# A change to a kernel

A Trainium2 kernel in raw Bass. Each change is traced through the code before it is run; then its result is given, and at the end why.

## The inputs

From the reference program:

~~~python
kernel_name = 'mk_adaln_ffn_d2_seqx_r4_fa6ca3'
~~~

The reference program's inputs, by name, type and shape:

~~~text
x: float32 [4, 512, 512]
cond_2048: float32 [4, 512]
L0_cond_W_ih: float32 [512, 1536]
L0_cond_W_hh: float32 [512, 1536]
L0_cond_b_ih: float32 [1536]
L0_cond_b_hh: float32 [1536]
L0_ffn_weight: float32 [512, 512]
L0_ffn_lora_A: float32 [8, 16, 512]
L0_ffn_lora_B: float32 [8, 512, 16]
L0_ffn_router_w: float32 [8, 512]
L1_ffn_gate_w: float32 [8, 512]
L1_ffn_gate_b: float32 [8]
L1_ffn_w1: float32 [8, 1024, 512]
L1_ffn_b1: float32 [8, 1024]
L1_ffn_w2: float32 [8, 512, 512]
L1_ffn_b2: float32 [8, 512]
~~~

## The kernel

This version passes the check below. Parts that the changes do not touch are left out, as marked.

~~~python
import numpy as np
import concourse.bass as bass
from concourse import mybir
from contextlib import ExitStack
F32 = mybir.dt.float32
F16 = mybir.dt.float16
I32 = mybir.dt.int32
U32 = mybir.dt.uint32
AX = mybir.AxisListType.X
ACT = mybir.ActivationFunctionType
ALU = mybir.AluOpType
B, T, D = 4, 512, 512
P = 128
K = D // P
# ... lines 15 to 19 left out
RANK = 16
HALF = (K * 2 * D + K * D) // 2
UPW = K * 2 * D
WIDTH = 1024
PER = 5
CUTS = tuple(HALF * i // PER for i in range(PER + 1))
GIB = G3 * N
LORA_SCALE = 32.0 / RANK
GROUP = 3
AS, WS = 16.0, 64.0
PS = AS * WS
FT = P
FB = T // FT
FN = B * FT
NT = (2 * FN + E * (P - 1)) // P
SLOT = 6
HEAD = 29
# ... lines 37 to 39 left out
PICKED, LAST_RING = 2, 4
# ... lines 41 to 52 left out
PARTS = ((0, 0), (1, 0), (0, 1))
UP = [(half, k, w, a) for half in range(2) for k in range(K) for w, a in PARTS + ((None, None),) * (k == K - 1)]
DOWN = [(k, w, a) for k in range(K) for w, a in PARTS]
UP_HALF = DOWN + [(None, None, None)]
LOW = [(k, w, a) for k in range(K) for w, a in PARTS]
GI = [(k, w, a) for k in range(K) for w, a in PARTS]
BASE = [(o, k, w, a) for o in range(K) for k in range(K) for w, a in PARTS]
SAMPLE = [(b, k, w, a) for k in range(K) for b in (0, 1) for w, a in PARTS] + \
         [(b, k, w, a) for b in (2, 3) for k in range(K) for w, a in PARTS]
BASE_CUT = {2: (0, 8), 3: (8, 16), 4: (16, 24), 5: (24, 26), 6: (26, 34), 7: (34, 38), 8: (38, 43), 9: (43, 48)}
SAMPLE_CUT = {12: (0, 6), 13: (6, 12), 14: (12, 18), 16: (18, 25), 17: (25, 30), 18: (30, 36), 19: (36, 42),
              20: (42, 48)}
UP_CUT = {-1: (0, 5), 0: (5, 12), 1: (12, 19), 2: (19, 26)}
# ... lines 66 to 71 stand in the diff
GRID_START = (4, 26, 50, 82)
GRID_DVE = {s + at: (b, j) for b, s in enumerate(GRID_START) for j, at in enumerate((0, 1, 4, 8, 12, 16))}
GRID_ABS = {s + 2 + 4 * k: (b, k) for b, s in enumerate(GRID_START) for k in range(K)}
# ... lines 75 to 105 left out
    for v, (first, n) in WINDOW.items():
# ... lines 107 to 115 left out
def adaln_ffn_kernel(nc, x, h0, grid, w_ih, w_hh, b_ih, b_hh, w_base, lora_a, lora_b, w_router,
# ... lines 117 to 123 left out
    with ctx:
        def sb(name, shape, dt):
            return ctx.enter_context(nc.sbuf_tensor(name, shape, dt))
# ... lines 127 to 133 left out
        wbase = sb("wbase", [P, 2, K, D], F16)
        wlr = sb("wlr", [P, 2, K, RW], F16)
        wlb = sb("wlb", [P, 2, D], F16)
# ... lines 137 to 139 left out
        hxs = sb("hxs", [P, 2, 2, K, B, FT], F16)
        xr = sb("xr", [P, K, B, FT], F32)
        x1 = sb("x1", [P, K, B, FT], F32)
        x1s = sb("x1s", [P, 2, K, B, FT], F16)
# ... lines 144 to 148 left out
        idt = sb("idt", [P, P], F32)
        id16 = sb("id16", [P, P], F16)
        tri = sb("tri", [P, P], F16)
        ones = sb("ones", [P, P], F16)
# ... lines 153 to 179 left out
        both = sb("both", [P, B, E], F16)
# ... lines 181 to 184 left out
        first = sb("first", [P, E], F32)
# ... lines 186 to 192 left out
        upto = sb("upto", [P, 2 * E, E], F32)
        eid_f = sb("eid_f", [P, 2 * E], F32)
        eid = sb("eid", [P, 2 * E], I32)
# ... lines 196 to 201 stand in the diff
        equal = tail[:, PICKED * B * P:(PICKED + 2) * B * P].rearrange("p (b c n) -> p b c n", b=B, c=2)
        tail32 = wbase[:, 1].rearrange("p k n -> p (k n)").bitcast(F32)
        count, in_tile = tail32[:, 0:P], tail32[:, P:P + PICKED * 2 * B].rearrange("p (j b c) -> p j b c", j=PICKED, b=B)
        ring_w = [wm[:, 0], wm[:, 1],
                  whh[:, :, :, :].rearrange("p w k n -> p (w k n)").rearrange("p (a b n) -> p a b n", a=2, b=2),
                  gi[:, :, :, :, :].rearrange("p a m b t -> p (a m b t)").bitcast(F16).rearrange(
# ... lines 208 to 252 left out
        axw = sig.rearrange("p (b e r) -> p b e r", b=B, e=E)
        axs = unit(4).rearrange("p (a n) -> p a n", a=2)
        got = [[xr_f[:, b * D:(b + 1) * D], x1s_f32[:, b * D:(b + 1) * D]] for b in range(B)]
        bank_g = [pb(f"bank_g{i}") for i in range(2)]
# ... lines 257 to 262 stand in the diff
        bank_glu, bank_lin, bank_down = bank[0:3]
        bank_xt = bank[3][:, :].bitcast(F16).rearrange("p (a k n) -> p a k n", a=2, k=K)
        bank_yt = half_l[0]
        p_low = [bk[:, 0:2 * RW].rearrange("p (b c) -> p b c", c=RW) for bk in bank_l]
        p_log, p_rank = (bank_l[1][:, i * B * E:(i + 1) * B * E].rearrange("p (b e) -> p b e", e=E) for i in range(2))
        p_count = bank_l[1][:, 2 * B * E:(2 * B + 1) * E]
        p_gw = bank_l[1][:, 2 * P:2 * P + B * K * E].rearrange("p (b k e) -> p b k e", b=B, k=K)
# ... lines 270 to 283 left out
        names = """
            const_in bias_in gate_bias_in h0_in bias_row_in b2_in mix_zero l0_in x_in grid_in block_in row_stored zeroed rows_zero
            setup_dve zero_set const_set warm wih_hi whh_hi b2_hi b1_mm b1_hi l0_hi wih_split whh_split b1_split b2_split l0_split moe_lo moe_hi
            bias_zero bi_sum bi_ready bias_hi bias_row h_hi h_new h_ready gates_mm now_in rz_pre n_pre rz_done n_done gru_chain h_kept
            x_hi x_split gi_mm gi_done grid_chain grid_a grid_r grid_hi
            gmt_mm gmt_out gw_mm gw_hi gw_split
            low_mm top_diff top_prob route_chain axw_done axt_mm mix_done mix_mm mix_out ax_hi ax_lo l0_mm x1_done x1_hi x1_lo
# ... lines 291 to 297 stand in the diff
        stored = [sem("stored_a"), sem("stored_b")]
        gi_stored = [sem("gi_stored_a"), sem("gi_stored_b")]
        gi_in = [sem("gi_in_a"), sem("gi_in_b")]
# ... lines 301 to 306 left out
        whh_in = [sem(f"whh_in_{gate}") for gate in "rzn"]
# ... lines 308 to 325 left out
        def _(sp):
# ... lines 327 to 348 left out
            def load_half(n, part):
                lo, hi = part * HALF // 2, (part + 1) * HALF // 2
# ... lines 351 to 444 left out
            def load_rows(f, j):
                if f or j > 1:
                    sp.wait_ge(S["xt_mm"], f * NT + max(j - 1, 0))
                sp.dma_start(xg[j % 2], x_rows[j * P:(j + 1) * P]).then_inc(rows_in[j % 2], 16)
            def store_y(f, j):
                sp.wait_ge(S["d_out"], f * NT + j + 2)
                sp.dma_start(y_rows[j * P:(j + 1) * P], yo[j % 2]).then_inc(y_stored[j % 2], 16)
            def gi_load(q, half, part):
                m = slice(part * G3 // 3, (part + 1) * G3 // 3)
                sp.dma_start(gi[:, half, m], gates_in[q].rearrange("p (m b t) -> p m b t", b=B, t=TB)[:, m]
                             ).then_inc(gi_in[half], 16)
            def load_block(f, q):
# ... lines 457 to 464 left out
                sp.dma_start(xr[:, :, :, q * TB:(q + 1) * TB], x[2 * f + q].rearrange("p k (b t) -> p k b t", b=B)
                             ).then_inc(S["block_in"], 16)
            def store_out(f, q):
                sp.wait_ge(S["final_done"], (f + 1) * B)
                sp.dma_start(out[2 * f + q].rearrange("p k (b t) -> p k b t", b=B), x1[:, :, :, q * TB:(q + 1) * TB]
                             ).then_inc(S["out_stored"], 16)
            def store_last(f):
                for b in range(B):
                    sp.wait_ge(S["final_done"], f * B + b + 1)
                    for q in range(2):
                        sp.dma_start(out[2 * f + q, :, :, b * TB:(b + 1) * TB], x1[:, :, b, q * TB:(q + 1) * TB]
                                     ).then_inc(S["out_stored"], 16)
# ... lines 477 to 508 left out
            for f in range(FB - 1):
                for s in range(20):
                    sp.wait_ge(S["h_ready"], (f + 1) * FT + s + 1)
                    load_head(f, s)
                for j in range(NT):
                    for u in range(SLOT):
                        sp.wait_ge(S["h_ready"], (f + 1) * FT + HEAD + j * SLOT + u + 1)
# ... lines 516 to 519 left out
            sp.wait_ge(S["h_ready"], FB * FT + 1)
# ... lines 521 to 529 left out
            sp.wait_ge(S["scattered"], FB * B * 2 * 16)
# ... lines 531 to 544 left out
            sp.wait_ge(S["out_stored"], 16 * 2 * (FB - 1 + B))
        @block.tensor
        def _(pe):
            mm = nc.tensor.matmul
# ... lines 549 to 571 left out
            def gi_piece(v, m, j):
                k, w, a = GI[j]
                if j == 0 and v * G3 + m >= len(bank):
                    pe.wait_ge(S["gi_done"], v * G3 + (m + 1 - len(bank)))
# ... lines 576 to 582 left out
            def low(f, half):
                for c in range(2):
                    for j, (k, w, a) in enumerate(LOW):
                        i = mm(p_low[half][:, c], hxs[:, f % 2, a, k, half * 2 + c], wlr[:, w, k],
                               start=(j == 0), stop=(j == len(LOW) - 1))
                i.then_inc(S["low_mm"], 1)
            def base(f, lo, hi):
                for o, k, w, a in BASE[lo:hi]:
# ... lines 591 to 596 stand in the diff
                           start=False, stop=(a == 1), skip_group_check=True)
                i.then_inc(S["l0_mm"], 1)
            def sample(f, lo, hi):
                for b, k, w, a in SAMPLE[lo:hi]:
                    if (b, w, a) == (0, 0, 0):
                        pe.wait_ge(S["x1_lo"], f * K + k + 1)
                    i = mm(bank[b][:, :], x1s[:, a, k, b], gm[:, w, b, k],
                           start=(k == 0 and w == 0 and a == 0), stop=(k == K - 1 and a == 1), skip_group_check=True)
                    if k == K - 1 and a == 1:
                        i.then_inc(S["sample_mm"], 1)
            def sub_hi(f, b):
                pe.wait_ge(S["x2_hi"], f * B + b + 1)
                mm(bank[b][:, :], neg16[:, :], x2s[b][:, 0], start=False, stop=True, skip_group_check=True
                   ).then_inc(S["x2_sub"], 1)
            def gate(f, b):
                if b == 0:
                    pe.wait_ge(S["x1_lo"], (f + 1) * K)
                for j, (k, w, a) in enumerate(LOW):
                    i = mm(p_log[:, b], x1s[:, a, k, b], gws[:, w, b, k], start=(j == 0), stop=(j == len(LOW) - 1))
                i.then_inc(S["gate_mm"], 1)
            def rank(f):
                pe.wait_ge(S["pick_done"], f + 1)
                for b in range(B):
                    for c in range(b + 1):
                        mm(p_rank[:, b], (tri if c == b else ones)[:, :], both[:, c], start=(c == 0), stop=(c == b))
                for c in range(B):
                    i = mm(p_count, ones[:, :], both[:, c], start=(c == 0), stop=(c == B - 1))
                i.then_inc(S["rank_mm"], 1)
            def head(s, f):
                if s == 0:
                    pe.wait_ge(S["h_kept"], (f + 1) * FT + 1)
# ... lines 628 to 630 left out
                if s == 2:
                    if f:
                        pe.wait_ge(S["final_done"], f * B)
                    else:
                        pe.wait_ge(S["gi_done"], NV * G3)
                if s == 5:
                    pe.wait_ge(S["axw_done"], f * 2 + 2)
# ... lines 638 to 640 left out
                    i.then_inc(S["axt_mm"], 1)
                if 7 <= s < 7 + K:
                    if s == 7:
                        pe.wait_ge(S["ax_lo"], f + 1)
# ... lines 645 to 647 left out
                if s == 15:
                    for b in range(B):
                        gate(f, b)
                if s == 17:
                    sub_hi(f, 0)
                    sub_hi(f, 1)
                if s == 18:
                    rank(f)
                if s in (19, 21):
# ... lines 657 to 670 stand in the diff
                    i = nc.tensor.transpose(half_l[0][0:RANKS, 0, b], mix[:, b], id16[:, :])
                i.then_inc(S["mix_mm"], 1)
            def turn_held(i):
                pe.wait_ge(S["held_split"], i + 1)
# ... lines 675 to 677 left out
                r.then_inc(S["held_mm"], 1)
            def add_held(f, i, b):
                if i == 0:
                    if b > 1:
                        pe.wait_ge(S["half_done"], b - 1)
                    mm(added[b][:, :], held_zero, held_t[0][:, 0].rearrange("p b n -> p (b n)"), start=True, stop=False,
                       skip_group_check=True)
                pe.wait_ge(S["held_lo"], i + 1)
# ... lines 686 to 689 left out
                if i == HELD - 1:
                    r.then_inc(S["held_mm"], 1)
            def turn_back(f, b, banks):
                pe.wait_ge(S["mix_out"], f + 1)
                pe.wait_ge(S["combined"], f * B + b + 1)
                for k in range(K):
                    nc.tensor.transpose(banks[b][:, k * P:(k + 1) * P], got[b][0][:, k * P:(k + 1) * P], idt[:, :])
                    r = mm(banks[b][:, k * P:(k + 1) * P], b2w[:, k * P:(k + 1) * P], mixt[:, b],
                           start=False, stop=True, skip_group_check=True)
                r.then_inc(S["back_mm"], 1)
            def last_end(f):
                pe.wait_ge(S["held_out"], HELD)
# ... lines 702 to 705 left out
                for b in range(2):
                    turn_back(f, b, turned)
# ... lines 708 to 710 left out
                turn_back(f, 2, turned)
                add_held(f, 1, 1)
                turn_back(f, 3, turned)
# ... lines 714 to 722 stand in the diff
                                   start=(b == 0), stop=(b == B - 1))
                i.then_inc(S["xt_mm"], 1)
            def keep_busy(f, s):
                if s == min(IDLE):
                    pe.wait_ge(S["slots_done"], f + 1)
                for _ in range(IDLE.get(s, 0)):
                    mm(bank_l[1][:, :], id16[:, :], gm[:, 0, 0, 0], start=True, stop=True, skip_group_check=True)
            def turn_rows(f, h, par):
                if f == FB - 1 and 2 * h + par < PICKED:
                    pick_rows(f, 2 * h + par)
                    return
                pe.wait_ge(rows_in[par], 16 * (uses(f, h, par) + int(f < FB - 1)))
                for a in range(2):
                    for k in range(K):
                        i = nc.tensor.transpose(bank_xt[:, a, k], xg[par][:, a * D + k * P:a * D + (k + 1) * P], id16[:, :])
                i.then_inc(S["xt_mm"], 1)
            def up(f, h, par, u):
                j = 2 * h + par
                if u < 0:
                    pe.wait_ge(S["xt_out"], f * NT + j + 1)
                    pe.wait_ge(up_in[j % ring(f)], 16 * (K + 1) * loads(f, j))
                    pe.wait_ge(S["y_done"], f * NT + j)
                for n in range(*UP_CUT[u]):
                    half, c = n // len(UP_HALF), n % len(UP_HALF)
                    k, w, a = UP_HALF[c]
                    bk = (bank_glu, bank_lin)[half]
                    if k is None:
                        mm(bk[:, :], ones_as[:, :], ring_b[j % ring(f)][:, half * D:(half + 1) * D],
                           start=False, stop=True).then_inc(S["up_mm"], 1)
                    else:
                        at = k * 2 * D + half * D
                        mm(bk[:, :], xgt[:, a, k], weights(f, j)[:, at // HALF, w, up_at(at)], start=(c == 0), stop=False)
# ... lines 755 to 760 left out
            def down(f, h, par, u):
                j = 2 * h + par
                if u == 3:
                    pe.wait_ge(S["yt_out"], f * NT + j + 1)
                    pe.wait_ge(down_in[j % ring(f)], 32 * loads(f, j))
                    if f == FB - 1 and j > NT - HELD:
                        pe.wait_ge(S["held_lo"], j - (NT - HELD))
                    else:
                        pe.wait_ge(S["d_out"], f * NT + j + 1)
                for n in range(*DOWN_CUT[u]):
                    k, w, a = DOWN[n]
                    i = mm(bank_down[:, :], yt[:, a, k], weights(f, j)[:, 1, w, up_at(UPW + k * D)],
                           start=(n == 0), stop=(n == len(DOWN) - 1))
                    if n == len(DOWN) - 1:
                        i.then_inc(S["down_mm"], 1)
# ... lines 776 to 781 stand in the diff
                    down(f, *before(h, par), u)
                if u == 5 and first:
                    up(f, *after(h, par), -1)
                    turn_y(f, h, par)
                if u == 5 and not first:
                    turn_y(f, h, par)
                    if more:
                        up(f, *after(h, par), -1)
                if u == 5 and f == FB - 1 and 2 * h + par in HELD_TURN:
                    turn_held(HELD_TURN.index(2 * h + par))
            def last_down(f, i):
# ... lines 793 to 809 stand in the diff
                for it in range(ODD - 1):
                    for par in (1, 0):
                        for u in range(SLOT):
                            step(it * 2 * SLOT + (HEAD + SLOT + (1 - par) * SLOT + u))
                            slot(f, it + (1 - par), par, u)
                for j in (NT - 2, NT - 1):
                    for u in range(SLOT):
                        step(HEAD + j * SLOT + u)
                        slot(f, j // 2, j % 2, u, more=j + 1 < NT)
                if not gru_on:
                    last_end(f)
# ... lines 821 to 828 stand in the diff
                if b or j:
                    pe.wait_ge(S["gmt_out"], b * K + j)
                for a in range(2):
# ... lines 832 to 875 left out
        def _(act):
            def run(dst, src, func, **kw):
                return nc.scalar.activation(dst, src, func, **kw)
# ... lines 879 to 884 left out
            def gru_rz(t):
                act.wait_ge(S["rz_pre"], t + 1)
                run(r_new.rearrange("p a o -> p (a o)"), pre[:, :, :].rearrange("p m b -> p (m b)"),
                    ACT.Sigmoid, scale=1 / PS).then_inc(S["rz_done"], 1)
            def gru_n(t):
                act.wait_ge(S["n_pre"], t + 1)
                run(seq_h[:, :, 0:1], n_new, ACT.Tanh, scale=1 / PS).then_inc(S["n_done"], 1)
# ... lines 892 to 896 left out
            def gi_out(v, m):
# ... lines 898 to 902 left out
                run(gi[:, 1 if 1 < v < 6 else 0, m, :, b],
                    bank[m % len(bank)][:, 0:B * n].rearrange("p (b t) -> p b t", b=B), ACT.Identity, bias=bi[:, m:m + 1]).then_inc(S["gi_done"], 1)
            def x_hi(v):
# ... lines 906 to 908 left out
                run(xs[x_of(v) % 2][:, 0], xv, ACT.Copy, scale=AS).then_inc(S["x_hi"], 1)
            def moe_hi(c):
# ... lines 911 to 915 left out
                lo, hi = CUTS[c % PER:c % PER + 2]
                run(wm[:, 1, q % 2, 0, lo:hi], wm32[0][:, q % 2 * HALF + lo:q % 2 * HALF + hi],
                    ACT.Copy, scale=WS).then_inc(S["moe_hi"], 1)
            def grid_abs(b, k):
                act.wait_ge(S["grid_chain"], b * GRID_CHAIN + 2)
                run(g_a, g_t, ACT.Abs, scale=-1.0, bias=iotf[:, k:k + 1]).then_inc(S["grid_a"], 1)
            def grid_hat(b, k):
# ... lines 923 to 927 left out
                run(g_r, g_a, ACT.Relu, scale=-WS, bias=ws_col[:, 0:1]).then_inc(S["grid_r"], 1)
                act.wait_ge(S["grid_r"], i + 1)
                run(gm[:, 0, b, k], g_r, ACT.Copy).then_inc(S["grid_hi"], 1)
            def grid_out(b, j):
# ... lines 932 to 934 left out
                run(gmt[j], half_l[0], ACT.Copy).then_inc(S["gmt_out"], 1)
            def l0_hi(q):
# ... lines 937 to 940 left out
                if q == 2:
                    run(wlr[:, 0, :, 0:P], stage_l0[:, 0:D].rearrange("p (k n) -> p k n", k=K), ACT.Copy, scale=WS)
                    run(wlb[:, 0], stage_l0[:, D:2 * D], ACT.Copy, scale=WS).then_inc(S["l0_hi"], 1)
# ... lines 944 to 947 left out
            def prelude(s):
# ... lines 949 to 953 left out
                if s == B2_AT:
                    act.wait_ge(S["bias_in"], 16 * 3)
                    run(b2_rows[:, 0], b2f, ACT.Copy).then_inc(S["b2_hi"], 1)
# ... lines 957 to 969 left out
                if s == GW_HI:
                    act.wait_ge(S["gw_mm"], B * K)
                    run(gws[:, 0], p_gw, ACT.Copy, scale=1 / WS).then_inc(S["gw_hi"], 1)
                if s + 1 in L0_AT:
                    l0_hi(L0_AT.index(s + 1))
                if s == B1_AT + 1:
                    act.wait_ge(S["b1_mm"], 1)
                    run(b1_rows[:, 0], bank_l[1][0:2 * K * E, 0:P], ACT.Copy, scale=WS).then_inc(S["b1_hi"], 1)
            def head(s, f):
                if s in (3, 17):
# ... lines 980 to 986 stand in the diff
                    act.wait_ge(S["x1_done"], f * K + s - 7)
                    run(x1s[:, 0, s - 8], x1[:, s - 8], ACT.Copy, scale=AS).then_inc(S["x1_hi"], 1)
                if s == 16:
                    x2_hi(f, 0)
                    x2_hi(f, 1)
                if s == 17:
                    x2_lo(f, 0)
# ... lines 994 to 996 left out
                if s in (19, 21):
                    x2_lo(f, (s - 15) // 2)
                if s == 24 and f < FB - 1:
                    mix_out(f)
                if s == HEAD - 2:
# ... lines 1002 to 1009 stand in the diff
            def y_held(f, i):
                act.wait_ge(S["down_mm"], f * NT + NT - HELD + i + 1)
                run(held_y[i][:, 0].rearrange("p b n -> p (b n)"), bank_down[:, :], ACT.Copy, scale=AS / PS
                    ).then_inc(S["held_hi"], 1)
            def held_out(i):
                act.wait_ge(S["held_mm"], i + 1)
                run(held_t[i], held_ps[i], ACT.Copy).then_inc(S["held_out"], 1)
            def last_end(f):
                def scaled(b):
                    act.wait_ge(gathered[b], (f + 1) * 32)
                    run(got[b][0], got[b][0], ACT.Copy, scale=kept_p[:, b, 0:1]).then_inc(S["scaled"], 1)
# ... lines 1021 to 1025 left out
            def x2_hi(f, b):
                act.wait_ge(S["sample_mm"], f * B + b + 1)
                run(x2s[b][:, 0], bank[b][:, :], ACT.Copy, scale=1 / WS).then_inc(S["x2_hi"], 1)
            def x2_lo(f, b):
# ... lines 1030 to 1040 stand in the diff
                act.wait_ge(y_stored[par], 16 * (uses(f, h, par) + 1))
                run(yo[par], bank_down[:, :], ACT.Copy, scale=1 / PS).then_inc(S["d_out"], 1)
            def slot(f, h, par, u, first=False, more=True):
                j = 2 * h + par
# ... lines 1045 to 1050 stand in the diff
                if u == 4:
                    act.wait_ge(S["y_done"], f * NT + j + 1)
                    run(ys[:, 0], yf, ACT.Copy).then_inc(S["y_hi"], 1)
                if u == 5:
                    if f == FB - 1 and j - 1 == NT - HELD:
                        y_held(f, 0)
                    elif not first:
                        down_out(f, *before(h, par))
                    act.wait_ge(S["yt_mm"], f * NT + j + 1)
                    run(yt, bank_yt, ACT.Copy).then_inc(S["yt_out"], 1)
                    if f == FB - 1 and j in HELD_TURN:
                        held_out(HELD_TURN.index(j))
            def end(f, i):
                if i == 1:
                    down_out(f, NT // 2, 0)
                if 4 <= i < 4 + B:
                    b = i - 4
                    act.wait_ge(gathered[b], (f + 1) * 32)
                    run(got[b][0], got[b][0], ACT.Copy, scale=tpr[:, 1, b, 0:1]).then_inc(S["scaled"], 1)
# ... lines 1070 to 1102 left out
            def wih_hi(c):
                act.wait_ge(wih_in[c], 16)
                run(wih_part(wih[:, 0].rearrange("p k n -> p (k n)"), c), wih_part(wm32[0], c), ACT.Copy,
                    scale=WS).then_inc(S["wih_hi"], 1)
            def whh_hi(q):
                act.wait_ge(whh_in[q], 16)
                run(part_of(whh[:, 0].rearrange("p k n -> p (k n)"), q), part_of(wm32[1], q), ACT.Copy,
                    scale=WS).then_inc(S["whh_hi"], 1)
# ... lines 1111 to 1125 left out
            run(bias_n[0:2 * 32], bias_f, ACT.Copy, scale=WS).then_inc(S["bias_hi"], 1)
# ... lines 1127 to 1146 left out
        def _(dve):
            V = nc.vector
            tt_, ts_, stt_ = V.tensor_tensor, V.tensor_scalar, V.scalar_tensor_tensor
            def gru(t):
                n = [0]
                def link(i):
                    n[0] += 1
                    i.then_inc(S["gru_chain"], 1)
                    dve.wait_ge(S["gru_chain"], t * GRU_CHAIN + n[0])
# ... lines 1156 to 1158 left out
                V.tensor_reduce(pre[:, :, :], terms, AX, ALU.add).then_inc(S["rz_pre"], 1)
# ... lines 1160 to 1172 left out
                dve.wait_ge(S["h_kept"], t + 1)
                V.tensor_copy(hs_hi, early_hi)
                dve.wait_ge(S["h_new"], t + 1)
                tt_(hs_lo, hh[:, :, 1], early_hi, ALU.subtract).then_inc(S["h_ready"], 1)
# ... lines 1177 to 1182 left out
            def moe_lo(c):
                q = c // PER
                lo, hi = CUTS[c % PER:c % PER + 2]
                dve.wait_ge(S["moe_hi"], c + 1)
                stt_(wm[:, 1, q % 2, 1, lo:hi], wm32[0][:, q % 2 * HALF + lo:q % 2 * HALF + hi],
                     WS, wm[:, 1, q % 2, 0, lo:hi], ALU.mult, ALU.subtract).then_inc(S["moe_lo"], 1)
# ... lines 1189 to 1219 left out
            def prelude(s):
# ... lines 1221 to 1231 left out
                if s == B2_AT + 1:
                    dve.wait_ge(S["b2_hi"], 1)
                    tt_(b2_rows[:, 1], b2f, b2_rows[:, 0], ALU.subtract).then_inc(S["b2_split"], 1)
# ... lines 1235 to 1240 left out
                if s == GW_HI + 1:
                    dve.wait_ge(S["gw_hi"], 1)
                    stt_(gws[:, 1], p_gw, 1 / WS, gws[:, 0], ALU.mult, ALU.subtract).then_inc(S["gw_split"], 1)
# ... lines 1244 to 1246 left out
                if s in L0_LO:
                    q, half = L0_LO[s]
# ... lines 1249 to 1251 left out
            def link(i):
                linked[0] += 1
                i.then_inc(S["route_chain"], 1)
                dve.wait_ge(S["route_chain"], linked[0])
# ... lines 1256 to 1266 left out
            def route_b():
                for b in range(B):
                    i = V.max_index(tix[:, b], top[:, b], lg[:, b])
                tt_(tdf[:, :, 0:1], top[:, :, 0:1], top[:, :, 1:2], ALU.subtract)
                tt_(tdf[:, :, 1:2], top[:, :, 1:2], top[:, :, 0:1], ALU.subtract).then_inc(S["top_diff"], 1)
                link(i)
                link(V.tensor_copy(tif[:, :, :], tix[:, :, 0:2]))
# ... lines 1274 to 1279 stand in the diff
                if s in (2, 16):
                    route_b()
                if s == 3:
                    route_c()
                    dve.wait_ge(S["top_prob"], f * 2 + 1)
                    link(tt_(tw[:, :, :, :], pick[:, :, :, :], tpr[:, 0].unsqueeze(3).to_broadcast([P, B, 2, E]), ALU.mult))
                    link(tt_(dense[:, :, :], tw[:, :, 0], tw[:, :, 1], ALU.add))
                if s == 4:
                    for q in range(2):
# ... lines 1289 to 1312 stand in the diff
                if s == 18:
                    dve.wait_ge(S["rank_mm"], f + 1)
                    link(tt_(over[:, :, :], p_count.unsqueeze(2).to_broadcast([P, E, K]),
                             full[:, :].unsqueeze(1).to_broadcast([P, E, K]), ALU.is_gt))
                    tt_(place[:, :, :], p_rank, own_at[:, :].unsqueeze(1).to_broadcast([P, B, E]), ALU.add)
                    link(V.tensor_reduce(tiles[:, :], over[:, :, :], AX, ALU.add))
                    link(V.tensor_tensor_scan(last[:, :], ones[:, 0:E], tiles[:, :], 0.0, ALU.mult, ALU.add))
                    link(tt_(first[:, :], last[:, :], tiles[:, :], ALU.subtract))
                if s == 19:
                    link(stt_(beyond[:, :], first[:, :], float(P), over_at[:, :], ALU.mult, ALU.add))
                    link(stt_(past[:, :, :], p_rank, float(P), beyond[:, :].unsqueeze(1).to_broadcast([P, B, E]),
                              ALU.is_ge, ALU.mult))
                    link(tt_(place[:, :, :], place[:, :, :], past[:, :, :], ALU.add))
                    link(tt_(tw[:, :, :, :], pick[:, :, :, :], place[:, :, :].unsqueeze(2).to_broadcast([P, B, 2, E]),
                             ALU.mult))
# ... lines 1328 to 1334 stand in the diff
                                 in_tile[:, j].unsqueeze(3).to_broadcast([P, B, 2, P]), ALU.is_equal))
                        tt_(hot[:, j], equal[:, :, 0], equal[:, :, 1], ALU.add).then_inc(S["hot_done"], 1)
                        dve.wait_ge(S["hot_done"], j + 1)
                if s == 21:
                    link(tt_(upto[:, :, :], last[:, :].unsqueeze(1).to_broadcast([P, 2 * E, E]),
                             iott[:, :].unsqueeze(2).to_broadcast([P, 2 * E, E]), ALU.is_le))
                    link(V.tensor_reduce(eid_f[:, :], upto[:, :, :], AX, ALU.add))
# ... lines 1342 to 1346 left out
                if s == 23:
# ... lines 1348 to 1351 left out
                    tt_(parts[:, :, 2], dense[:, :, :], parts[:, :, 0], ALU.subtract).then_inc(S["mix_done"], 1)
            def slot(f, h, par, u):
                j = 2 * h + par
                if u == 2:
                    dve.wait_ge(S["up_mm"], 2 * (f * NT + j) + 2)
                    dve.wait_ge(S["sig_done"], f * NT + j + 1)
                    tt_(sig, bank_lin[:, :], sig, ALU.mult).then_inc(S["lin_done"], 1)
                if u == 3:
                    dve.wait_ge(S["lin_done"], f * NT + j + 1)
                    stt_(yf, bank_glu[:, :], AS / (PS * PS), sig, ALU.mult, ALU.mult).then_inc(S["y_done"], 1)
                if u == 4:
                    dve.wait_ge(S["y_hi"], f * NT + j + 1)
                    tt_(ys[:, 1], yf, ys[:, 0], ALU.subtract).then_inc(S["y_lo"], 1)
                if u == 5 and f == FB - 1:
                    last_slot(f, j)
            def last_slot(f, j):
# ... lines 1368 to 1372 left out
                if j == 1:
                    link(tt_(held_p, beyond_at, tpr[:, 1].unsqueeze(1).to_broadcast([P, HELD, B, 2]), ALU.mult))
                    tt_(kept_p, tpr[:, 1], held_p[:, 0], ALU.subtract).then_inc(S["held_prob"], 1)
                    dve.wait_ge(S["held_prob"], 1)
# ... lines 1377 to 1386 left out
                if j in (4, 6):
# ... lines 1388 to 1391 left out
                    r.then_inc(S["held_split"], 1)
                    dve.wait_ge(S["held_split"], i + 1)
                if j == NT - 1:
                    y_held(0)
            def y_held(i):
                dve.wait_ge(S["held_hi"], i + 1)
                stt_(held_y[i][:, 1].rearrange("p b n -> p (b n)"), bank_down[:, :], AS / PS,
                     held_y[i][:, 0].rearrange("p b n -> p (b n)"), ALU.mult, ALU.subtract).then_inc(S["held_lo"], 1)
            def last_end(f):
# ... lines 1401 to 1404 left out
                def add_back(b):
                    dve.wait_ge(S["back_mm"], f * B + b + 1)
                    tt_(x1[:, :, b], turned[b][:, :].rearrange("p (k t) -> p k t", k=K), x1[:, :, b], ALU.add
                        ).then_inc(S["half_done"], 1)
                def add_held(b):
                    dve.wait_ge(S["held_mm"], HELD + b + 1)
                    dve.wait_ge(S["half_done"], b + 1)
                    stt_(x1[:, :, b], added[b][:, :].rearrange("p (k t) -> p k t", k=K), 1 / AS, x1[:, :, b],
                         ALU.mult, ALU.add).then_inc(S["final_done"], 1)
# ... lines 1414 to 1424 left out
                add_held(2)
                add_held(3)
            def end(f, i):
# ... lines 1428 to 1434 stand in the diff
                    dve.wait_ge(S["scaled"], f * B + b + 1)
                    stt_(got[b][0], got[b][1], tpr[:, 1, b, 1:2], got[b][0], ALU.mult, ALU.add
                         ).then_inc(S["combined"], 1)
            def blk(g, gru_on):
                f = g - 1
                def step(s):
                    if gru_on:
# ... lines 1442 to 1492 left out
            V.tensor_copy(hs_hi, early_hi).then_inc(S["h_hi"], 1)
            tt_(hs_lo, hh[:, :, 1], early_hi, ALU.subtract).then_inc(S["h_ready"], 1)
            whh_lo(0)
            dve.wait_ge(S["bias_hi"], 1)
            low = slice(32, 32 + 1)
            stt_(bias_n[low], bias_f[low], WS, bias_n[low], ALU.mult, ALU.subtract).then_inc(S["bias_row"], 1)
# ... lines 1499 to 1507 left out
        def _(pool):
            Q = nc.gpsimd
            def keep(t, par, col):
                pool.wait_ge(S["h_ready"], t + 2)
                Q.tensor_copy(hxs[:, par, :, :, :, col].rearrange("p s k b -> p s (k b)"), hs_new
                              ).then_inc(S["h_kept"], 1)
            def scatter(f, b):
                if b == 0:
                    pool.wait_ge(S["slots_done"], f + 1)
                    pool.wait_ge(S["xt_mm"], f * NT) if f else pool.wait_ge(S["zeroed"], 16 * NT)
                pool.wait_ge(S["x2_lo"], f * B + b + 1)
# ... lines 1519 to 1521 left out
            def gather(f, b):
                at = slot_u if f < FB - 1 else slot_c
                if b == 0:
                    for par in range(2):
                        pool.wait_ge(y_stored[par], 16 * (uses(f, ODD if par else EVEN, par) + int(f < FB - 1)))
                    pool.wait_ge(S["sample_mm"], (f + 1) * B)
                    if f == FB - 1:
                        pool.wait_ge(S["held_prob"], 1)
# ... lines 1530 to 1533 left out
            def blk(g, gru_on):
                f = g - 1
                if gru_on:
                    if f:
                        pool.wait_ge(S["l0_mm"], f * 4)
# ... lines 1539 to 1546 left out
                if f == FB - 2:
                    pool.wait_ge(S["l0_mm"], (f + 1) * K)
                    Q.memset(spare_rows[:, 0:4 * D], 0.0).then_inc(S["rows_zero"], 1)
# ... lines 1550 to 1557 left out
            Q.memset(warm, 0.0).then_inc(S["warm"], 1)
            Q.memset(bias_f, 0.0).then_inc(S["bias_zero"], 1)
            Q.memset(bias_n[:, :], 0.0).then_inc(S["bias_zero"], 1)
            Q.memset(bias_to[:, :], 0.0).then_inc(S["bias_zero"], 1)
            pool.wait_ge(S["bias_zero"], 3)
            Q.memset(bias_to[:, 4:8 * B:8], AS).then_inc(S["bias_zero"], 1)
            pool.wait_ge(S["gate_bias_in"], 16 * 2)
            Q.tensor_tensor(bi[:, 0:2 * K], bi[:, 0:2 * K], bh[:, 0:2 * K], ALU.add).then_inc(S["bi_sum"], 1)
            pool.wait_ge(S["bi_sum"], 1)
            Q.tensor_scalar(bi[:, :], bi[:, :], PS, None, ALU.mult).then_inc(S["bi_ready"], 1)
            for n in ("h_kept", "d_out"):
                Q.sem_inc(S[n], 1)
            for s in y_stored:
                Q.sem_inc(s, 16)
# ... lines 1572 to 1577 stand in the diff
            Q.tensor_copy(iott[:, 0:E], iote[:, :])
            Q.tensor_scalar(iott[:, E:], iote[:, :], float(E), None, ALU.add)
            Q.tensor_scalar(full[:, :], iote[:, 0:K], float(P), float(P), ALU.mult, ALU.add)
            Q.tensor_scalar(own_at[:, :], iote[:, :], float(P), None, ALU.mult)
            Q.tensor_scalar(over_at[:, :], iote[:, :], -float(P), float(P * (E - 1)), ALU.mult, ALU.add
                            ).then_inc(S["const_set"], 1)
            for s in range(FT):
                keep(s, 0, s)
                if s == FT - 8:
                    pool.wait_ge(S["row_stored"], 16 * 2)
                    pool.wait_ge(S["b2_in"], 16 * 3)
                    Q.memset(brow[:, :, :].rearrange("p i n -> p (i n)"), 0.0).then_inc(S["rows_zero"], 1)
# ... lines 1590 to 1637 left out
~~~

## The check

Each version is built for the chip and then run in the instruction-level simulator with its race detector on. The run must end, and the outputs must be finite and agree with the reference within bounds. A version can fail by a data race, a semaphore race, a deadlock, NaN or inf, wrong values, a read of memory that it has not written, or a refusal by the build. The simulator fills memory that was never written with NaN and refuses most reads of bytes that still belong to an earlier tile.

## Change 1, to the kernel above

~~~diff
--- before.py
+++ after.py
@@ -66,6 +66,9 @@
 DOWN_CUT = {3: (0, 5), 4: (5, 12)}
 IDLE = {21: 4, 22: 5, 23: 5, 24: 4, 25: 5, 26: 5, 27: 4, **{FT - TAIL + i: 5 for i in (2, 3, 4)},
         **{FT - TAIL + i: 3 for i in (5, 6, 7, 8)}}
+EARLY = 96
+EARLY_BASE = [(o, k, w, a) for o in (0, 1, 3, 2) for k in range(K) for w, a in PARTS]
+EARLY_CUT = {0: (0, 3), 2: (3, 12), 3: (12, 21), 4: (21, 30), 5: (30, 34), 6: (34, 39), 7: (39, 44), 8: (44, 48)}
 RW = P + E
 RANKS = 96
 GRID_CHAIN = 2 + K
@@ -196,6 +199,7 @@
         ws_col = sb("ws_col", [P, 1], F32)
         gws = sb("gws", [P, 2, B, K, E], F16)
         neg16 = sb("neg16", [P, P], F16)
+        none = sb("none", [P, P], F16)
         warm = sb("warm_col", [P, 1], F32)[:, :]
         tail = wbase[:, 0].rearrange("p k n -> p (k n)")
         hot = tail[:, 0:PICKED * B * P].rearrange("p (j b n) -> p j b n", j=PICKED, b=B)
@@ -257,6 +261,7 @@
         bank = [pb(f"bank{i}") for i in range(4)]
         bank_l = [pb(f"bank_l{i}") for i in range(2)]
         turned = [bank_g[0], bank_g[1], bank_l[1], bank[3]]
+        back = [bank, bank, [bank_l[0], bank_l[1], bank_l[0], bank_l[1]]]
         added = [bank[0], bank[1], bank_g[0], bank_g[1]]
         held_ps = [bk[:, :].bitcast(F16).rearrange("p (a b n) -> p a b n", a=2, b=B) for bk in bank_g]
         half_l = [bk[:, :].bitcast(F16).rearrange("p (a k n) -> p a k n", a=2, k=K) for bk in bank_l]
@@ -291,7 +296,7 @@
             sample_mm x2_hi x2_sub x2_lo gate_mm pick_done rank_mm slots_done eid_done hot_done scattered
             xt_mm xt_out up_mm sig_done lin_done y_done y_hi y_lo yt_mm yt_out down_mm d_out
             scaled combined back_mm final_done out_stored
-            held_prob held_split held_mm held_out held_hi held_lo half_done
+            held_prob held_split held_mm held_out held_hi held_lo half_done none_set pick_half
         """.split()
         S = {n: sem(n) for n in names}
         stage_in = [sem("stage_in_a"), sem("stage_in_b")]
@@ -591,6 +596,26 @@
                     mm(bank[o][:, :], wbase[:, w, k, o * P:(o + 1) * P],
                        hxs[:, f % 2, a, k].rearrange("p b t -> p (b t)"),
                        start=(k == 0 and w == 0 and a == 0), stop=False, skip_group_check=True)
+            def columns(v, t):
+                return v.rearrange("p (b t) -> p b t", b=B)[:, :, t]
+            def clear(v):
+                mm(v, none[:, :], wlb[:, 0], start=True, stop=False, skip_group_check=True)
+            def early_base(f, lo, hi):
+                if lo == 0:
+                    pe.wait_ge(S["none_set"], 1)
+                    pe.wait_ge(S["h_kept"], f * FT + EARLY + 1)
+                    pe.wait_ge(S["y_done"], f * NT)
+                for o, k, w, a in EARLY_BASE[lo:hi]:
+                    if (k, w, a) == (0, 0, 0):
+                        if o == 2:
+                            pe.wait_ge(S["d_out"], f * NT + 1)
+                        clear(bank[o][:, :])
+                    mm(columns(bank[o][:, :], slice(0, EARLY)), wbase[:, w, k, o * P:(o + 1) * P],
+                       hxs[:, f % 2, a, k, :, 0:EARLY], start=False, stop=False, skip_group_check=True)
+            def late_base(f):
+                for o, k, w, a in BASE:
+                    mm(columns(bank[o][:, :], slice(EARLY, FT)), wbase[:, w, k, o * P:(o + 1) * P],
+                       hxs[:, f % 2, a, k, :, EARLY:], start=False, stop=False, skip_group_check=True)
             def lora(f, o):
                 for w, a in PARTS:
                     i = mm(bank[o][:, :], wlb[:, w, o * P:(o + 1) * P], axs[:, a],
@@ -657,14 +682,42 @@
                     sub_hi(f, (s - 15) // 2)
                 if s in SAMPLE_CUT:
                     sample(f, *SAMPLE_CUT[s])
-                if s == 24 and f < FB - 1:
+                if s == 24:
                     turn_mix(f)
                 if s == HEAD - 2:
                     turn_rows(f, 0, 0)
-                if s == HEAD - 1 and f == FB - 1:
-                    turn_mix(f)
                 if s == HEAD - 1:
                     up(f, 0, 0, -1)
+            def last_head(f):
+                pe.wait_ge(S["h_kept"], (f + 1) * FT + 1)
+                pe.wait_ge(S["final_done"], f * B - 1)
+                low(f, 0)
+                pe.wait_ge(S["final_done"], f * B)
+                low(f, 1)
+                late_base(f)
+                for half in range(2):
+                    pe.wait_ge(S["axw_done"], f * 2 + half + 1)
+                    for b in (2 * half, 2 * half + 1):
+                        i = nc.tensor.transpose(bank_l[half][:, b % 2 * P:(b % 2 + 1) * P],
+                                                axw[:, b].rearrange("p e r -> p (e r)"), idt[:, :])
+                    i.then_inc(S["axt_mm"], 1)
+                pe.wait_ge(S["ax_lo"], f + 2)
+                for o in range(K):
+                    lora(f, o)
+                sample(f, 0, 18)
+                for b in range(B):
+                    gate(f, b)
+                sample(f, 18, 27)
+                rank(f)
+                sample(f, 27, 29)
+                sub_hi(f, 0)
+                sub_hi(f, 1)
+                sample(f, 29, 40)
+                sub_hi(f, 2)
+                sample(f, 40, 48)
+                sub_hi(f, 3)
+                turn_rows(f, 0, 0)
+                up(f, 0, 0, -1)
             def turn_mix(f):
                 pe.wait_ge(S["mix_done"], f + 1)
                 for b in range(B):
@@ -714,9 +767,11 @@
                 add_held(f, 1, 2)
                 add_held(f, 1, 3)
             def pick_rows(f, j):
-                pe.wait_ge(S["x2_lo"], (f + 1) * B)
                 pe.wait_ge(S["hot_done"], j + 1)
                 for a in range(2):
+                    if a:
+                        i.then_inc(S["pick_half"], 1)
+                        pe.wait_ge(S["x2_lo"], (f + 1) * B)
                     for k in range(K):
                         for b in range(B):
                             i = mm(bank_g[a][:, k * P:(k + 1) * P], x2s[b][:, a, k * P:(k + 1) * P], hot[:, j, b],
@@ -776,6 +831,8 @@
             def slot(f, h, par, u, first=False, more=True):
                 if u < 3:
                     up(f, h, par, u)
+                if u == 2 and first and f == FB - 1:
+                    turn_mix(f)
                 if u == 3 and more:
                     turn_rows(f, *after(h, par))
                 if u in DOWN_CUT and not first:
@@ -793,17 +850,21 @@
                 if i < 2:
                     down(f, NT // 2, 0, 3 + i)
                 if i >= 5:
-                    turn_back(f, i - 5, bank)
+                    if f == FB - 2 and i >= 7:
+                        pe.wait_ge(S["final_done"], f * B + i - 6)
+                    turn_back(f, i - 5, back[f])
             def blk(g, gru_on):
                 f = g - 1
                 def step(s):
                     if gru_on:
                         gru(g * FT + s)
-                for s in range(HEAD):
+                for s in range(HEAD if gru_on else 0):
                     step(s)
-                    if gru_on and s in IDLE:
+                    if s in IDLE:
                         keep_busy(f, s)
                     head(s, f)
+                if not gru_on:
+                    last_head(f)
                 for u in range(SLOT):
                     step(HEAD + u)
                     slot(f, 0, 0, u, first=True)
@@ -821,8 +882,10 @@
                     return
                 for i in range(TAIL):
                     step(HEAD + NT * SLOT + i)
-                    if gru_on:
+                    if g < FB - 1:
                         keep_busy(f, HEAD + NT * SLOT + i)
+                    elif i in EARLY_CUT:
+                        early_base(g, *EARLY_CUT[i])
                     last_down(f, i)
             def turn_grid(b, j):
                 pe.wait_ge(S["grid_chain"], (b + 1) * GRID_CHAIN)
@@ -980,7 +1043,12 @@
                     which = int(s == 17)
                     act.wait_ge(S["top_diff"], f * 2 + which + 1)
                     run(tpr[:, which], tdf[:, :, :], ACT.Sigmoid, scale=1 / PS).then_inc(S["top_prob"], 1)
-                if s == 5:
+                if s == 5 and f == FB - 1:
+                    for half in range(2):
+                        act.wait_ge(S["axt_mm"], f + half + 1)
+                        cols = slice(half * 2 * P, (half + 1) * 2 * P)
+                        run(axs[:, 0, cols], bank_l[half][:, 0:2 * P], ACT.Copy, scale=LORA_SCALE / WS).then_inc(S["ax_hi"], 1)
+                if s == 5 and f < FB - 1:
                     act.wait_ge(S["axt_mm"], f + 1)
                     run(axs[:, 0], bank_l[0][:, :], ACT.Copy, scale=LORA_SCALE / WS).then_inc(S["ax_hi"], 1)
                 if 8 <= s < 8 + K:
@@ -1002,8 +1070,6 @@
                     if f:
                         act.wait_ge(S["up_mm"], 2 * f * NT)
                     rows_out(f, 0, 0)
-                if s == HEAD - 1 and f == FB - 1:
-                    mix_out(f)
             def mix_out(f):
                 act.wait_ge(S["mix_mm"], f + 1)
                 run(mixt[:, :, :], half_l[0][0:RANKS, 0], ACT.Copy).then_inc(S["mix_out"], 1)
@@ -1030,11 +1096,13 @@
                 act.wait_ge(S["x2_sub"], f * B + b + 1)
                 run(x2s[b][:, 1], bank[b][:, :], ACT.Copy, scale=1 / WS).then_inc(S["x2_lo"], 1)
             def rows_out(f, h, par):
-                act.wait_ge(S["xt_mm"], f * NT + (2 * h + par) + 1)
                 if f == FB - 1 and 2 * h + par < PICKED:
+                    act.wait_ge(S["pick_half"], 2 * h + par + 1)
                     run(xgt[:, 0].rearrange("p k n -> p (k n)"), bank_g[0][:, :], ACT.Copy)
+                    act.wait_ge(S["xt_mm"], f * NT + (2 * h + par) + 1)
                     run(xgt[:, 1].rearrange("p k n -> p (k n)"), bank_g[1][:, :], ACT.Copy).then_inc(S["xt_out"], 1)
                 else:
+                    act.wait_ge(S["xt_mm"], f * NT + (2 * h + par) + 1)
                     run(xgt, bank_xt, ACT.Copy).then_inc(S["xt_out"], 1)
             def down_out(f, h, par):
                 act.wait_ge(S["down_mm"], f * NT + (2 * h + par) + 1)
@@ -1045,6 +1113,8 @@
                 if u == 1:
                     act.wait_ge(S["up_mm"], 2 * (f * NT + j) + 1)
                     run(sig, bank_glu[:, :], ACT.Sigmoid, scale=1.702 / PS).then_inc(S["sig_done"], 1)
+                if u == 2 and first and f == FB - 1:
+                    mix_out(f)
                 if u == 3 and more:
                     act.wait_ge(S["up_mm"], 2 * (f * NT + j) + 2)
                     rows_out(f, *after(h, par))
@@ -1274,6 +1344,18 @@
             def route_c():
                 link(tt_(pick[:, :, :, :], iote[:, :].unsqueeze(1).unsqueeze(1).to_broadcast([P, B, 2, E]),
                          tif[:, :, :].unsqueeze(3).to_broadcast([P, B, 2, E]), ALU.is_equal))
+            def x1_sum(f, o):
+                if o == 0:
+                    dve.wait_ge(S["block_in"], (f + 1) * 32)
+                    if f:
+                        dve.wait_ge(S["out_stored"], f * 32)
+                dve.wait_ge(S["l0_mm"], f * K + o + 1)
+                stt_(x1[:, o].rearrange("p b t -> p (b t)"), bank[o][:, :], 1 / PS,
+                     xr[:, o].rearrange("p b t -> p (b t)"), ALU.mult, ALU.add).then_inc(S["x1_done"], 1)
+            def x1_low(f, o):
+                dve.wait_ge(S["x1_hi"], f * K + o + 1)
+                stt_(x1s[:, 1, o].rearrange("p b t -> p (b t)"), x1[:, o].rearrange("p b t -> p (b t)"), AS,
+                     x1s[:, 0, o].rearrange("p b t -> p (b t)"), ALU.mult, ALU.subtract).then_inc(S["x1_lo"], 1)
             def head(s, f):
                 if s in (1, 15):
                     route_a(int(s == 15), f)
@@ -1289,24 +1371,23 @@
                         tt_(axw[:, 2 * q:2 * q + 2], p_low[q][:, :, 0:P].rearrange("p b (e r) -> p b e r", e=E),
                             dense[:, 2 * q:2 * q + 2].unsqueeze(3).to_broadcast([P, 2, E, RANK]), ALU.mult
                             ).then_inc(S["axw_done"], 1)
-                if s == 6:
+                if s == 6 and f == FB - 1:
+                    for half in range(2):
+                        dve.wait_ge(S["ax_hi"], f + half + 1)
+                        cols = slice(half * 2 * P, (half + 1) * 2 * P)
+                        stt_(axs[:, 1, cols], bank_l[half][:, 0:2 * P], LORA_SCALE / WS, axs[:, 0, cols], ALU.mult, ALU.subtract
+                             ).then_inc(S["ax_lo"], 1)
+                if s == 6 and f < FB - 1:
                     dve.wait_ge(S["ax_hi"], f + 1)
                     stt_(axs[:, 1], bank_l[0][:, :], LORA_SCALE / WS, axs[:, 0], ALU.mult, ALU.subtract
                          ).then_inc(S["ax_lo"], 1)
                 if 7 <= s < 7 + K:
-                    o = s - 7
-                    if o == 0:
-                        dve.wait_ge(S["block_in"], (f + 1) * 32)
-                        if f:
-                            dve.wait_ge(S["out_stored"], f * 32)
-                    dve.wait_ge(S["l0_mm"], f * K + o + 1)
-                    stt_(x1[:, o].rearrange("p b t -> p (b t)"), bank[o][:, :], 1 / PS,
-                         xr[:, o].rearrange("p b t -> p (b t)"), ALU.mult, ALU.add).then_inc(S["x1_done"], 1)
-                if 11 <= s < 11 + K:
-                    o = s - 11
-                    dve.wait_ge(S["x1_hi"], f * K + o + 1)
-                    stt_(x1s[:, 1, o].rearrange("p b t -> p (b t)"), x1[:, o].rearrange("p b t -> p (b t)"), AS,
-                         x1s[:, 0, o].rearrange("p b t -> p (b t)"), ALU.mult, ALU.subtract).then_inc(S["x1_lo"], 1)
+                    x1_sum(f, s - 7)
+                low_at = 8 if f == FB - 1 else 11
+                if low_at <= s < low_at + K:
+                    x1_low(f, s - low_at)
+                if s == 14 and f == FB - 1:
+                    link(V.tensor_tensor_scan(count, ones[:, :], ones[:, :], 0.0, ALU.mult, ALU.add))
                 if s == 17:
                     route_c()
                     tt_(both[:, :, :], pick[:, :, 0], pick[:, :, 1], ALU.add).then_inc(S["pick_done"], 1)
@@ -1328,7 +1409,6 @@
                     link(V.tensor_reduce(slot_f[:, :, :], tw[:, :, :, :], AX, ALU.add))
                     V.tensor_copy(slot_u[:, :, :], slot_f[:, :, :]).then_inc(S["slots_done"], 1)
                 if s == 20 and f == FB - 1:
-                    link(V.tensor_tensor_scan(count, ones[:, :], ones[:, :], 0.0, ALU.mult, ALU.add))
                     for j in range(PICKED):
                         link(ts_(in_tile[:, j], slot_f[:, :, :], 1.0 - P * j, None, ALU.add))
                         link(tt_(equal, count.unsqueeze(1).unsqueeze(1).to_broadcast([P, B, 2, P]),
@@ -1428,7 +1508,7 @@
                 if i >= 5:
                     b = i - 5
                     dve.wait_ge(S["back_mm"], f * B + b + 1)
-                    tt_(x1[:, :, b], bank[b][:, :].rearrange("p (k t) -> p k t", k=K), x1[:, :, b], ALU.add
+                    tt_(x1[:, :, b], back[f][b][:, :].rearrange("p (k t) -> p k t", k=K), x1[:, :, b], ALU.add
                         ).then_inc(S["final_done"], 1)
                 if 4 <= i < 4 + B:
                     b = i - 4
@@ -1572,6 +1652,7 @@
             Q.memset(zeros, 0.0).then_inc(S["zero_set"], 1)
             Q.memset(b2w[:, :], 0.0)
             Q.memset(mix[:, :, :], 0.0).then_inc(S["mix_zero"], 1)
+            Q.memset(none[:, :], 0.0).then_inc(S["none_set"], 1)
             for const, value in ((ones, 1.0), (ones_as, AS)):
                 Q.memset(const[:, :], value)
             pool.wait_ge(S["const_in"], 16 * 3)
~~~

### Trace

1. Hunks in the diff's order.
- Constants EARLY=96, EARLY_BASE and EARLY_CUT.
- New tile `none` [P,P] F16, 256 bytes per partition.
- List `back`: f=0,1 use `bank`; f=2 uses bank_l[0], bank_l[1], bank_l[0], bank_l[1].
- Semaphores `none_set` and `pick_half`.
- PE `columns`, `clear`, `early_base`, `late_base` on bank[0..3], reading wbase and hxs.
- PE `last_head` replaces the stepped head for f=3; `turn_mix` moves to slot 0, u==2.
- `pick_rows`: the `x2_lo` wait moves between the halves and `pick_half` is raised.
- PE tail: `turn_back` uses `back[f]` with `final_done` waits; the last GRU tail runs `early_base`.
- ACT: ax_hi in two halves, mix_out moved, rows_out in two waits.
- DVE: ax_lo in two halves, x1_low from s=8, count scan at s==14, `back[f]` in end.
- Pool: memset of `none`.

2. Sizes. FB=4 and FT=128. E*RANK must fill P for the axw rearrange, so E=8 and NT=(1024+8*127)//128=15. HEAD+NT*SLOT=29+90=119, leaving 9 tail steps, i=0..8. EARLY_CUT runs 0-3, 3-12, 12-21, 21-30, 30-34, 34-39, 39-44, 44-48: all 48 entries, none twice.

3. Does `early_base(3, ...)` read unwritten hxs columns? It runs in blk g=3. `h_kept` starts at 1 through `Q.sem_inc(S[n], 1)`, and each keep adds 1. The wait is 3*128+96+1=481, so 480 keeps are complete, covering columns 0..95 of block 3. Parity is f%2=1. Pool still writes columns 96..127, but the read is `hxs[:, f % 2, a, k, :, 0:EARLY]`, which shares no byte with them. Block 2 reads parity 0. The `late_base` columns follow the wait for 4*128+1.

4. Are banks 0, 1 and 3 free at tail i=0? `y_done` ≥ 45 means every DVE read of bank_glu and bank_lin for f=2 is over, and the ACT sigmoid came earlier through `sig_done`. bank[3] is bank_xt; `up(f, ..., -1)` for j=14 already waited on `xt_out` 45. Bank 2 starts at index 36, in cut 6. Its wait is `d_out` ≥ 46, which is 1 initial plus 45 down_outs. The last down_out is at ACT end i==1, fed by PE downs at i=0,1. No cycle arises.

5. Do the accumulation bits hold? `clear` multiplies `none` by `wlb[:, 0]` with start=True over 512 columns, so the bank holds zero with all bits set. wlb was loaded and scaled in the prelude, and `none` is ordered by `none_set`. The Trainium skill's PSUM page says that start clears bits over the whole bank and that a matmul without it adds where the bit is set. Early columns (4x96), late columns (4x32) and lora all use start=False. Each bank gets one clear, at (k,w,a)==(0,0,0). Output [128,4,96] matches the moving operand [128,4,96].

6. Does anything overwrite these banks between early and late? `turn_back(f, i - 5, back[f])` for f=2 writes only bank_l, and DVE reads `back[f][b]`, the same list. low and the axw transposes use bank_l, and the gates use bank_g. Nothing printed touches bank[0..3] in between.

7. Reuse of bank_l in the f=2 tail. bank_l[0] held bank_yt, whose j=14 read PE waited for in `down` u==3. At i=7, b=2 waits `final_done` 8+1=9, the DVE read of b=0. At i=8, b=3 waits 10. DVE raises 9 at i=5 and 10 at i=6, so no later PE work is needed. keep_busy would write bank_l[1], but `if g < FB - 1` excludes g=3.

8. last_head, bank_l. `low(f, 0)` waits `final_done` 11, meaning b=0,1,2 of f=2 have been read, so bank_l[0] is free. `low(f, 1)` waits 12. The half-0 transposes wait `axw_done` 7 and half 1 waits 8, after DVE has read the matching p_low. The route_a reads precede axw on DVE.

9. Counts for ax. axt_mm, ax_hi and ax_lo are each 3 before f=3. ACT waits axt_mm 4 and 5; DVE waits ax_hi 4 and 5; PE waits `ax_lo` f+2=5. Columns 0:256 and 256:512 carry b=0,1 and b=2,3, matching the layout lora reads. ACT and DVE use one bank_l at different times, since DVE's half follows ACT's ax_hi for it. The later gate writes to bank_l[1] follow ax_lo 5.

10. With x1_low moved to s=8, can `sample` overwrite bank[1] before x1_sum(1) reads it? DVE order is sum0; sum1, low0; sum2, low1; sum3, low2; low3. SAMPLE's k=0 waits x1_lo 13 (low0) and then writes banks 0 and 1. Both sums precede low0 on DVE, whose queue the Trainium skill's tensor-engine page calls strict FIFO; low0's completion is signalled after sum1's. Banks 2 and 3 begin at index 24, after the k=3 wait of 16. The margin is exactly one bank, and it holds. Low0 waits x1_hi from ACT s=8, which needs only x1_done 13.

11. Circular wait in the rest of last_head? gate gives DVE its logits; sample(18,27) raises sample_mm for b=0,1, which ACT x2_hi needs. rank waits `pick_done`, set at DVE s=17 from routing alone. sub_hi(0) and sub_hi(1) then wait on x2_hi 0 and 1, already fed. sample(29,40) passes index 36, so b=2 is complete before sub_hi(2); 40-48 completes b=3 before sub_hi(3). Some ACT lines around s=18 are left out; the PE's sequence of `sample_mm` and `x2_sub` increments agrees with the old one.

12. The count scan at s==14 writes wbase[:,1]. x1_sum(3) on DVE already waited l0_mm 16, raised by a lora matmul after late_base, so PE has finished with wbase. `hot` and `equal` come later still.

13. pick_rows. Half a=0 reads x2s[b][:,0] of all b; PE passed x2_hi 16 in sub_hi(3). Half a=1 waits x2_lo 16. `i.then_inc(S["pick_half"], 1)` sits on the last a=0 matmul. ACT reads bank_g[0] after pick_half while PE writes bank_g[1], a different bank. For j=1, PE rewrites bank_g[0] only after `up(f,0,0,-1)` waited xt_out 46. xgt is still guarded by the up_mm waits before rows_out.

14. turn_mix at u==2 writes bank_l[0] after ax is consumed. turn_y at u==5 writes the same bank. It transposes ys, whose low half follows y_hi, and ACT issues mix_out at u==2 ahead of y_hi at u==4. turn_y's own wait is left out, but y_lo is what it must read. DVE's mix_done at s=23 precedes all of this, so there is no deadlock.

15. Weighing. No fault was found in bank lifetimes, counts or wait cycles. The riskiest new access is the sample write to bank[1] after the earlier x1_lo, closed by `x1_sum(f, s - 7)` being issued ahead of `x1_low(f, s - low_at)` in each step. Next is bank_l reuse, closed by `pe.wait_ge(S["final_done"], f * B + i - 6)`. Left-out aliases and the SBUF total remain a small risk, with only 256 bytes added. The forecast is a pass.

Verdict before the run: it passes the check (chance of passing: 83 in 100).

### Result

The version passed the check. It also gave the right result on a Trainium2 chip.

## Why change 1 passed

A near version failed with a data race:

~~~text
PsumBankConflict: PSUM bank conflict (core 0): Activation READ(bank_l0) and the earlier PE WRITE(bank_l0) both use PSUM bank 6, partitions 0-31, and nothing orders them: the earlier instruction is PE instruction #39951 and engine Activation is only synchronized with PE instructions through #39949.
Prior Instruction I-45732 :  PE Matmult out=[dt.float32@bank_l0_set+384:[[512, 128], [1, 128]]] in=[dt.float32@idt_set:[[128, 128], [1, 128]], dt.float32@wih_set+1920:[[6144, 128], [1, 128]]] start_tensor_calc=True stop_tensor_calc=True is_transpose=True tile_size=(128, 128) tile_position=(0, 0)  update:S[axt_mm]++1
[cut]
~~~

From that version to this one:

~~~diff
--- before.py
+++ after.py
@@ -699,6 +699,6 @@
                     pe.wait_ge(S["axw_done"], f * 2 + half + 1)
                     for b in (2 * half, 2 * half + 1):
-                        i = nc.tensor.transpose(bank_l[0][:, b * P:(b + 1) * P], axw[:, b].rearrange("p e r -> p (e r)"),
-                                                idt[:, :])
+                        i = nc.tensor.transpose(bank_l[half][:, b % 2 * P:(b % 2 + 1) * P],
+                                                axw[:, b].rearrange("p e r -> p (e r)"), idt[:, :])
                     i.then_inc(S["axt_mm"], 1)
                 pe.wait_ge(S["ax_lo"], f + 2)
@@ -1048,5 +1048,5 @@
                         act.wait_ge(S["axt_mm"], f + half + 1)
                         cols = slice(half * 2 * P, (half + 1) * 2 * P)
-                        run(axs[:, 0, cols], bank_l[0][:, cols], ACT.Copy, scale=LORA_SCALE / WS).then_inc(S["ax_hi"], 1)
+                        run(axs[:, 0, cols], bank_l[half][:, 0:2 * P], ACT.Copy, scale=LORA_SCALE / WS).then_inc(S["ax_hi"], 1)
                 if s == 5 and f < FB - 1:
                     act.wait_ge(S["axt_mm"], f + 1)
@@ -1376,5 +1376,5 @@
                         dve.wait_ge(S["ax_hi"], f + half + 1)
                         cols = slice(half * 2 * P, (half + 1) * 2 * P)
-                        stt_(axs[:, 1, cols], bank_l[0][:, cols], LORA_SCALE / WS, axs[:, 0, cols], ALU.mult, ALU.subtract
+                        stt_(axs[:, 1, cols], bank_l[half][:, 0:2 * P], LORA_SCALE / WS, axs[:, 0, cols], ALU.mult, ALU.subtract
                              ).then_inc(S["ax_lo"], 1)
                 if s == 6 and f < FB - 1:
~~~

The easiest place to break was the split LoRA transpose in `last_head`. PE transposes `b`=0,1, raises `axt_mm` to 4, then waits for `axw_done` 8 and transposes `b`=2,3. ACT starts reading half 0 at `axt_mm` 4, and nothing holds PE's second pair back until that read ends.

In the near version both pairs wrote `bank_l[0]`. The message names a PE write at `bank_l0_set+384`, which is 3*128, so `b`=3, with `update:S[axt_mm]++1`. ACT was synchronized only through #39949 and the write is #39951; #39949 is likely the last half-0 transpose and the read likely half 0's copy. Columns 0:256 and 384:512 are disjoint, but the rule in the message and on the Trainium skill's PSUM page goes by bank and partitions, not by address.

Here `bank_l[half][:, b % 2 * P:(b % 2 + 1) * P]` sends the second pair to `bank_l[1]`, and ACT and DVE read `bank_l[half][:, 0:2 * P]`. PE's second pair follows DVE's `p_low[1]` reads through `axw_done` 8. ACT's half-1 read waits for `axt_mm` 5, and DVE's read of each half waits for `ax_hi` 4 or 5. The later writes to these banks follow `ax_lo` 5.

The trace in hindsight. The forecast was right. Steps 8 and 9 decided it: half 1 goes to the other bank after `axw_done` 8, and each reader waits for its own count. They never put the direct question of PE's second pair against ACT's still running first read, so that risk closed only by implication, and step 15 ranked the `sample` write highest. Recounted: 481 for `h_kept`, 46 for `d_out`, 9 and 10 for `final_done`, 13 for `x1_lo`.

Step 6 rested on left-out lines for the GRU gates' banks, step 11 for ACT around s=18, step 14 for `turn_y`'s wait. The pass settles those doubts for the simulator, and the chip run gave the right result.

To carry over. When a PSUM handoff is split into halves so that a reader can start early, check that the producer's second half writes a different bank from the one being read; disjoint columns of one bank do not separate two engines.
